# Gated cross-attention block followed by a gated token-shift feed-forward

A Trainium2 kernel in raw Bass, and a series of changes to it. Each change is traced through the code, then its result is given.

The kernel walks blocks of 512 tokens: `step(i, ffn, pre)` runs block i's attention together with the feed-forward of block i-1 and the normalization, queries and maxima of block i+1. The tensor engine forms most products from high and low halves (`PRODUCTS`) into a small set of PSUM banks: three `s_bank` for maxima and scores, three `g_bank` for projections, and `o_bank` and `d_bank` for attention sums, denominators and transposes. The scalar engine copies high parts and applies `Exp`, `Tanh` and `Relu`; the vector and Pool engines make low parts, maxima, residuals and token differences. Every engine has its own instruction stream, and across engines counting semaphores such as `reduced`, `p_full`, `q_lo` and `x2_ready` order accesses to the shared banks and buffers.

## The inputs

The reference program's inputs, by name, type and shape:

~~~text
x: float32 [4, 2048, 512]
ctx_1024: float32 [4, 154, 512]
g_xattn: float32 [1]
g_ffn: float32 [1]
L0_xattn_Wq: float32 [512, 512]
L0_xattn_Wk: float32 [512, 512]
L0_xattn_Wv: float32 [512, 512]
L0_xattn_Wo: float32 [512, 512]
L0_ffn_W_r: float32 [512, 512]
L0_ffn_W_k: float32 [512, 512]
L0_ffn_W_v: float32 [512, 512]
L0_ffn_mu_r: float32 [512]
L0_ffn_mu_k: float32 [512]
~~~

## The kernel

This version passes the check below. Parts that the changes do not touch are left out, as marked.

~~~python
from contextlib import ExitStack
import concourse.bass as bass
from concourse import mybir
F32 = mybir.dt.float32
F32R = mybir.dt.float32r
F16 = mybir.dt.float16
ALU = mybir.AluOpType
ACT = mybir.ActivationFunctionType
AX = mybir.AxisListType
HI, LO = 0, 1
PRODUCTS = ((HI, HI), (HI, LO), (LO, HI))
def flamingo_block(nc, x, ctx_tokens, g_xattn, g_ffn, Wq, Wk, Wv, Wo, W_r, W_k, W_v, mu_r, mu_k, out):
    B, T, D = x.shape
    S = ctx_tokens.shape[1]
    H = 16
    DH = D // H
    P = 128
    C = D // P
    G = H // 4
    N = 512
    TT = N // P
    BLOCKS = B * T // N
    PER_BATCH = T // N
    TAIL = 32
    OVER = P + TAIL - S
    SCALE = float(DH) ** -0.5
    EPS = 1e-5
# ... lines 28 to 30 left out
    k_scratch = nc.dram_tensor("k_scratch", [B, P, 2, G, P], F32, kind="Internal").ap()
    kt_scratch = nc.dram_tensor("kt_scratch", [P, 2, G, B * TAIL], F32, kind="Internal").ap()
    v_scratch = nc.dram_tensor("v_scratch", [B, P, 2, D], F16, kind="Internal").ap()
    vt_scratch = nc.dram_tensor("vt_scratch", [B, TAIL, 2, D], F16, kind="Internal").ap()
    with ExitStack() as ctx:
        def sb(name, shape, dt):
            return ctx.enter_context(nc.sbuf_tensor(name, shape, dt))
        def psum(name):
            return ctx.enter_context(nc.psum_tensor(name, [P, 512], F32))
        def sem(name):
            return ctx.enter_context(nc.semaphore(name))
# ... lines 42 to 126 left out
        diff_ready = sem("diff_ready")
        xk_mixed, xk_hi = sem("xk_mixed"), sem("xk_hi")
        xr_mixed, xr_hi = sem("xr_mixed"), sem("xr_hi")
        xk_lo, xr_lo = ([sem(n + "_lo12"), sem(n + "_lo03")] for n in ("xk", "xr"))
        k_done, relu_ready, k2_ready, k2_hi, k2_lo = (sem(n) for n in ("k_done", "relu_ready", "k2_ready", "k2_hi", "k2_lo"))
        r_done, th_ready, v_done, u_ready, out_ready = (sem(n) for n in ("r_done", "th_ready", "v_done", "u_ready", "out_ready"))
        WO_BANK, Q_BANK = (0, 1, 2, 1), (2, 0, 1, 2)
        K_BANK, R_BANK, V_BANK = (0, 1, 2, 0), (1, 0, 2, 1), (2, 1, 0, 2)
        SCORE_UNITS, MAX_UNITS = G * 5, TT * G + TT
        score_bank = [s_bank[(m + 1) % 3] for m in range(SCORE_UNITS)]
        max_bank = [s_bank[(SCORE_UNITS + n) % 3] for n in range(MAX_UNITS)]
        xT_bank = s_bank + [g_bank[0]]
        x2_bank = [(o_bank, d_bank)[t % 2] for t in range(TT)]
        mT_bank = o_bank
        KV_LOADS = 13
        early = ((Wk, buf1), (Wv, buf2), (Wq, WqT))
        late = ((Wo, WoT), (W_k, WkT2), (W_r, WrT), (W_v, WvT2))
        weights = early + late
        EARLY_UNITS, ALL_UNITS = C * len(early), C * len(weights)
        ring_nat = ring[:, 0:C * D].rearrange("p (c n) -> p c n", c=C)
        def late_units(n):
            return range(EARLY_UNITS + 3 * n, min(EARLY_UNITS + 3 * n + 3, ALL_UNITS))
        def nat_place(u):
            return u % 8 if u < EARLY_UNITS else u % 4
        def nat(u):
            place = nat_place(u)
            return x1[:, place, :] if place < 4 else ring_nat[:, place - 4, :]
        def nat_loads(u):
            return sum(nat_place(v) == nat_place(u) for v in range(u + 1))
        ctx_nat = ring[:, C * D:C * D + 2 * D].rearrange("p (m n) -> p m n", m=2)
        ctx_bank = (o_bank, d_bank)
        TILES, COLUMN = (1, 2, 2), (0, 2 * P, 0)
        FIRST_TILE, FIRST_UNIT = (0, 1, 3), (0, G + 1, 2 * G + 3)
        KV_UNITS = 3 * G + 5
# ... lines 161 to 163 left out
        def x_tile(t, first=False):
            return th[:, :] if first and t == 3 else xa[:, t % 3, :]
        block = ctx.enter_context(nc.Block())
        def wait_lo(eng, pair, i, c):
            later(eng, pair[c in (0, 3)], 2 * i + 1 + c // 2)
        def later(eng, semaphore, value):
            if not isinstance(value, int) or value > 0:
                eng.wait_ge(semaphore, value)
        @block.sync
        def _(sp):
# ... lines 174 to 218 left out
            for col, g in enumerate((g_xattn, g_ffn)):
                sp.dma_start(gate[:, col:col + 1], g.rearrange("(a n) -> a n", a=1).to_broadcast([P, 1])).then_inc(small_loaded, 16)
            for n, m in enumerate((mu_r, mu_k)):
                sp.dma_start(mu[:, n, :], m.rearrange("(c p) -> p c", p=P), allow_slow_non_contiguous=True).then_inc(small_loaded, 16)
# ... lines 223 to 239 left out
            def step(i, ffn, pre):
                if pre:
                    sp.wait_ge(xT_done, (i + 1) * TT)
                    wait_lo(sp, xk_lo, i - 1, 2)
                    load_xa(i + 1, 0)
                    wait_lo(sp, xr_lo, i - 1, 2)
                    load_xa(i + 1, 1)
                    load_xa(i + 1, 2)
                if not ffn:
                    for u in range(EARLY_UNITS + C, ALL_UNITS):
                        load_weight(u)
                    sp.wait_ge(w_transposed, ALL_UNITS)
                for t in range(TT):
                    if t == TT - 1 and pre:
                        sp.wait_ge(xT_done, (i + 1) * TT + 1)
                        load_xa(i + 1, 3)
                    if ffn:
                        store_out(i - 1, t)
                    if t == TT - 1 and pre:
                        load_kv(i + 1)
                    load_x1(i, t)
# ... lines 261 to 269 left out
        def _(pool):
# ... lines 271 to 313 left out
            def difference(i, c):
                if c == 0:
                    pool.wait_ge(x2_ready, i * TT + TT)
                    pool.wait_ge(x2_first, i + 1)
                    later(pool, out_ready, i * TT)
                if c == 3:
                    pool.wait_ge(p_lo, (i + 1) * SCORE_UNITS)
                nc.gpsimd.tensor_tensor(diff[c], x2[:, c, 1:N + 1], x2[:, c, 0:N], ALU.subtract).then_inc(diff_ready, 1)
            def mix_low(i, dst, c, src, hi_ready, lo_ready):
                pool.wait_ge(hi_ready, i * C + c + 1)
                nc.gpsimd.tensor_tensor(dst[:, LO, c, :], src[c], dst[:, HI, c, :].bitcast(F32), ALU.subtract).then_inc(lo_ready[0], 1)
            def q_low(i, g):
                pool.wait_ge(q_copied, i * G + g + 1)
                nc.gpsimd.tensor_tensor(buf4[:, LO, g, :], tmp[:, 0, :], buf4[:, HI, g, :].bitcast(F32), ALU.subtract).then_inc(q_lo, 1)
            def k2_low(i, c):
                pool.wait_ge(k2_hi, i * C + c + 1)
                nc.gpsimd.tensor_tensor(buf1[:, LO, c, :], k2[c % 2], buf1[:, HI, c, :].bitcast(F32), ALU.subtract).then_inc(k2_lo, 1)
            def attn_low(i, g):
                pool.wait_ge(attn_hi, i * G + g + 1)
                nc.gpsimd.tensor_tensor(buf3[:, LO, g, :], tmp[:, 0, :], buf3[:, HI, g, :].bitcast(F32), ALU.subtract).then_inc(attn_lo, 1)
            for t in range(TT):
                norm(0, 0, t)
            for g in range(G):
                q_low(0, g)
            def step(i, ffn, pre):
                if ffn:
                    for c in (1, 2):
                        mix_low(i - 1, buf2, c, diff, xr_hi, xr_lo)
                    for c in range(C):
                        k2_low(i - 1, c)
                for g in range(1, G):
                    attn_low(i, g - 1)
                    if pre:
                        norm(0, i + 1, g - 1)
                attn_low(i, G - 1)
                if pre:
                    norm(0, i + 1, 3)
                for t in range(TT):
                    norm(1, i, t)
                if pre:
                    q_low(i + 1, 0)
                    q_low(i + 1, 1)
                for c in range(C):
                    difference(i, c)
                    if c >= 2 and pre:
                        q_low(i + 1, c)
                for c in (1, 2):
                    mix_low(i, buf3, c, xk32, xk_hi, xk_lo)
            step(0, False, True)
            with pool.Fori(1, BLOCKS - 1) as i:
                step(i, True, True)
            step(BLOCKS - 1, True, False)
            for c in (1, 2):
                mix_low(BLOCKS - 1, buf2, c, diff, xr_hi, xr_lo)
            for c in range(C):
                k2_low(BLOCKS - 1, c)
        @block.scalar
        def _(act):
            def high(dst, src, done):
                nc.scalar.activation(dst, src, ACT.Copy).then_inc(done, 1)
            def weight_high(u):
                act.wait_ge(w_transposed, u + 1)
                high(weights[u // C][1][:, HI, :, P * (u % C):P * (u % C) + P], g_bank[u % 3][:, :].rearrange("p (c n) -> p c n", c=C), w_hi)
            def ctx_high(item):
                for m in range(TILES[item]):
                    col = COLUMN[item] + P * m
                    act.wait_ge(ctx_transposed, FIRST_TILE[item] + m + 1)
                    if item == 2:
                        act.wait_ge(kv_done, G + 1)
                    high(buf3[:, HI, :, col:col + P], ctx_bank[m][:, :].rearrange("p (c n) -> p c n", c=C), ctx_hi)
            def keys_high(item):
                width = P * TILES[item]
                for g in range(G):
                    u = FIRST_UNIT[item] + g
                    act.wait_ge(kv_done, u + 1)
                    if item == 2:
                        act.wait_ge(kv_stored[0], 32)
                    high(buf4[:, HI, g, COLUMN[item]:COLUMN[item] + width], s_bank[u % 3][:, 0:width], kv_hi)
            def values_high(item):
                for m in range(TILES[item]):
                    u = FIRST_UNIT[item] + G + m
                    act.wait_ge(kv_done, u + 1)
                    if item == 0:
                        act.wait_ge(mask_ready, 1)
                        nc.scalar.activation(v_place(0, 0)[:, HI, :], s_bank[u % 3][:, :], ACT.Copy, scale=mask[:, :]).then_inc(kv_hi, 1)
                    else:
                        if item == 2:
                            act.wait_ge(kv_stored[1], 64)
                        high(v_place(item, m)[:, HI, :], s_bank[u % 3][:, :], kv_hi)
# ... lines 403 to 405 left out
            keys_high(0)
            ctx_high(1)
            values_high(0)
            for u in range(2 * C, EARLY_UNITS):
                weight_high(u)
            def norm1(i, t, first=False):
                act.wait_ge(norm_ready[0], i * TT + t + 1)
                nc.scalar.activation(x_tile(t, first), x_tile(t, first), ACT.Identity, bias=nb[:, 0, t:t + 1],
                                     scale=rstd[:, 0, t:t + 1]).then_inc(xn1_ready, 1)
            for t in range(TT):
                norm1(0, t, True)
            act.wait_ge(small_loaded, 64)
            nc.scalar.activation(gate_tanh[:, 0:2], gate[:, 0:2], ACT.Tanh).then_inc(gates_ready, 1)
            keys_high(1)
            ctx_high(2)
            values_high(1)
            keys_high(2)
            values_high(2)
            def norm2(i, t, pre):
                if t >= 2:
                    act.wait_ge(x2_done, i * TT + t - 1)
                elif pre:
                    act.wait_ge(xT_done, (i + 1) * TT + t + 2)
                act.wait_ge(norm_ready[1], i * TT + t + 1)
                nc.scalar.activation(xa[:, 1 + t % 2, :], x1[:, t, :], ACT.Identity, bias=nb[:, 1, t:t + 1],
# ... lines 431 to 435 left out
            def q_high(i, g):
                act.wait_ge(q_done, i * G + g + 1)
                high(buf4[:, HI, g, :], g_bank[Q_BANK[g]][:, :], q_hi)
                if g:
                    act.wait_ge(q_lo, i * G + g)
                else:
                    later(act, attn_lo, i * G)
                high(tmp[:, 0, :], g_bank[Q_BANK[g]][:, :], q_copied)
            def k_relu(i, c):
# ... lines 445 to 449 left out
                else:
                    wait_lo(act, xk_lo, i, 3)
                nc.scalar.activation(k2[c % 2], g_bank[K_BANK[c]][:, :], ACT.Relu).then_inc(relu_ready, 1)
            def k_square(i, c):
# ... lines 454 to 458 left out
            def relu_squared(i, c):
                k_relu(i, c)
                k_square(i, c)
                k2_high(i, c)
            def exps(i, g, n):
                u = i * 5 * G + 5 * g + n
                bank = score_bank[5 * g + n]
                act.wait_ge(scores_done, u + 1)
                if n == 0:
                    if g == 0:
                        wait_lo(act, xk_lo, i - 1, 0)
                        wait_lo(act, xk_lo, i - 1, 1)
                        later(act, xr_mixed, i * C)
                    later(act, av_done, i * G + g)
                nc.scalar.activation(pq[:, n, HI, :], bank[:, :], ACT.Exp, scale=SCALE).then_inc(p_hi, 1)
                m = 5 * g + n
                if m == 1:
                    wait_lo(act, xr_lo, i - 1, 3)
                if m >= 2:
                    act.wait_ge(p_lo, u - 1)
                nc.scalar.activation(p32[m % 2], bank[:, :], ACT.Exp, scale=SCALE).then_inc(p_full, 1)
            def tanh_r(i, t):
                act.wait_ge(r_done, i * TT + t + 1)
                if t:
                    act.wait_ge(out_ready, i * TT + t)
                else:
                    act.wait_ge(k2_lo, (i + 1) * C)
                nc.scalar.activation(th[:, :], g_bank[R_BANK[t]][:, :], ACT.Tanh, scale=0.5).then_inc(th_ready, 1)
            def attn_high(i, g):
                act.wait_ge(attn32_ready, i * G + g + 1)
                high(buf3[:, HI, g, :], tmp[:, 0, :], attn_hi)
            def x2_copy(i, t):
# ... lines 491 to 493 left out
                nc.scalar.activation(x2[:, :, 1 + P * t:1 + P * t + P],
                                     x2_bank[t][:, :].rearrange("p (c n) -> p c n", c=C), ACT.Copy).then_inc(x2_ready, 1)
            def mix_high(i, dst, c, src, mixed_ready, hi_ready):
                act.wait_ge(mixed_ready, i * C + c + 1)
                high(dst[:, HI, c, :], src[c], hi_ready)
# ... lines 499 to 504 left out
            act.wait_ge(kv_stored[1], 64)
            act.wait_ge(kv_stored[2], 64)
            for g in range(G):
                q_high(0, g)
            mT_copy(0)
            def step(i, ffn, pre):
                if ffn:
                    for c in range(C):
                        mix_high(i - 1, buf2, c, diff, xr_mixed, xr_hi)
                else:
                    for u in late_units(0):
                        weight_high(u)
                exps(i, 0, 0)
                exps(i, 0, 1)
                if ffn:
                    relu_squared(i - 1, 0)
                exps(i, 0, 2)
                if ffn:
                    relu_squared(i - 1, 1)
                exps(i, 0, 3)
                exps(i, 0, 4)
                if ffn:
                    relu_squared(i - 1, 2)
                    relu_squared(i - 1, 3)
                else:
                    for u in late_units(1):
                        weight_high(u)
                for g in range(1, G):
                    exps(i, g, 0)
                    exps(i, g, 1)
                    exps(i, g, 2)
                    if ffn:
                        tanh_r(i - 1, g - 1)
                    exps(i, g, 3)
                    exps(i, g, 4)
                    attn_high(i, g - 1)
                    if not ffn:
                        for u in late_units(1 + g):
                            weight_high(u)
                    if g >= 2 and pre:
                        norm1(i + 1, g - 2)
                if pre:
                    norm1(i + 1, 2)
                if ffn:
                    tanh_r(i - 1, TT - 1)
                else:
                    for u in late_units(1 + G):
                        weight_high(u)
                attn_high(i, G - 1)
                if pre:
                    for t in range(3):
                        xT_high(i + 1, t)
                    norm1(i + 1, 3)
                norm2(i, 0, pre)
                if pre:
                    xT_high(i + 1, 3)
                norm2(i, 1, pre)
# ... lines 562 to 589 left out
        def _(dve):
            def low(dst, src, hi, done):
                nc.vector.tensor_tensor(dst, src, hi.bitcast(F32), ALU.subtract).then_inc(done, 1)
            dve.wait_ge(heads_ready, 1)
            nc.vector.tensor_copy(negsel[:, :, :].rearrange("p h s -> p (h s)"), th[:, :]).then_inc(dve_small, 1)
            def weight_low(units):
                for u in units:
                    dve.wait_ge(w_hi, u + 1)
                    wT, cols = weights[u // C][1], slice(P * (u % C), P * (u % C) + P)
                    low(wT[:, LO, :, cols], g_bank[u % 3][:, :].rearrange("p (c n) -> p c n", c=C), wT[:, HI, :, cols], w_lo)
            def ctx_low(item):
                for m in range(TILES[item]):
                    cols = slice(COLUMN[item] + P * m, COLUMN[item] + P * m + P)
                    dve.wait_ge(ctx_hi, FIRST_TILE[item] + m + 1)
                    low(buf3[:, LO, :, cols], ctx_bank[m][:, :].rearrange("p (c n) -> p c n", c=C), buf3[:, HI, :, cols], ctx_lo)
            def keys_low(item):
                cols = slice(COLUMN[item], COLUMN[item] + P * TILES[item])
                for g in range(G):
                    u = FIRST_UNIT[item] + g
                    dve.wait_ge(kv_hi, u + 1)
                    low(buf4[:, LO, g, cols], s_bank[u % 3][:, 0:P * TILES[item]], buf4[:, HI, g, cols], kv_lo)
            def values_low(item):
                for m in range(TILES[item]):
                    u, v = FIRST_UNIT[item] + G + m, v_place(item, m)
                    dve.wait_ge(kv_hi, u + 1)
                    if item == 0:
                        nc.vector.scalar_tensor_tensor(v[:, LO, :], s_bank[u % 3][:, :], mask[:, :], v[:, HI, :],
                                                       ALU.mult, ALU.subtract).then_inc(kv_lo, 1)
                    else:
                        nc.vector.tensor_tensor(v[:, LO, :], s_bank[u % 3][:, :], v[:, HI, :], ALU.subtract).then_inc(kv_lo, 1)
            def moments(which, i, t, src):
                n = i * TT + t + 1
                nc.vector.bn_stats(stats[:, which, t, :], src).then_inc(bn_ready[which], 1)
                dve.wait_ge(bn_ready[which], n)
                nc.vector.tensor_tensor(nm[:, which, t:t + 1], stats[:, which, t, 1:2], stats[:, which, t, 4:5], ALU.add).then_inc(sum_ready[which], 1)
                nc.vector.bn_aggr(mv[:, which, t, :], stats[:, which, t, :]).then_inc(aggr_ready[which], 1)
                dve.wait_ge(aggr_ready[which], n)
                dve.wait_ge(sum_ready[which], n)
                nc.vector.tensor_scalar(nm[:, which, t:t + 1], nm[:, which, t:t + 1], -0.5, None, ALU.mult).then_inc(mean_ready[which], 1)
            def moments1(i, t, first=False):
                dve.wait_ge(xa_loaded[t], 16 * (i + 1))
                moments(0, i, t, x_tile(t, first))
            weight_low(range(2 * C))
            dve.wait_ge(tails_ready, 1)
            nc.vector.reduce_max(mask[:, :], mx[:, 0, 0:B], AX.X).then_inc(mask_ready, 1)
            ctx_low(0)
            keys_low(0)
            ctx_low(1)
            values_low(0)
            weight_low(range(2 * C, EARLY_UNITS))
            for t in range(TT):
                moments1(0, t, True)
            keys_low(1)
            ctx_low(2)
            values_low(1)
            keys_low(2)
            values_low(2)
            dve.wait_ge(gates_ready, 1)
            nc.vector.tensor_scalar(gate[:, 2:3], gate_tanh[:, 0:1], 1.0, None, ALU.mult).then_inc(dve_small, 1)
            nc.vector.tensor_scalar(gate[:, 3:4], gate_tanh[:, 1:2], 0.5, None, ALU.mult).then_inc(dve_small, 1)
            dve.wait_ge(dve_small, 3)
            dve.wait_ge(consts_ready, 1)
            dve.wait_ge(small_loaded, 64)
            def xT_low(i, t):
                dve.wait_ge(xT_hi, i * TT + t + 1)
# ... lines 655 to 657 left out
            def reduce_max(i, n):
                if n == 0:
                    later(dve, mT_done, i)
                dve.wait_ge(max_done, i * MAX_UNITS + n + 1)
                g, t = n // (TT + 1), n % (TT + 1)
                if t < TT:
                    nc.vector.reduce_max(mm[:, t, 4 * g:4 * g + 4], max_bank[n][:, :].rearrange("p (h s) -> p h s", h=4), AX.X).then_inc(reduced, 1)
                else:
                    nc.vector.reduce_max(mx[:, :, 4 * g:4 * g + 4], max_bank[n][:, :].rearrange("p (t h s) -> p t h s", t=TT, h=4), AX.X).then_inc(reduced, 1)
            def whole_max(i):
                dve.wait_ge(reduced, (i + 1) * MAX_UNITS)
                nc.vector.tensor_tensor(mm[:, :, 0:H], mm[:, :, 0:H], mx[:, :, :], ALU.max).then_inc(mm_ready, 1)
            def p_low(i, g, n):
                dve.wait_ge(p_full, i * 5 * G + 5 * g + n + 1)
                nc.vector.tensor_tensor(pq[:, n, LO, :], p32[(5 * g + n) % 2], pq[:, n, HI, :], ALU.subtract).then_inc(p_lo, 1)
            def attend(i, g):
                dve.wait_ge(av_done, i * G + g + 1)
                if g:
                    dve.wait_ge(attn_lo, i * G + g)
                nc.vector.reciprocal(tmp[:, 0, :], d_bank[:, :]).then_inc(recip_ready, 1)
                dve.wait_ge(recip_ready, i * G + g + 1)
                nc.vector.tensor_tensor(tmp[:, 0, :], o_bank[:, :], tmp[:, 0, :], ALU.mult).then_inc(attn32_ready, 1)
            def output(i, t):
                dve.wait_ge(th_ready, i * TT + t + 1)
                dve.wait_ge(v_done, i * TT + t + 1)
                nc.vector.scalar_tensor_tensor(th[:, :], th[:, :], 1.0, g_bank[V_BANK[t]][:, :], ALU.add, ALU.mult).then_inc(u_ready, 1)
                dve.wait_ge(u_ready, i * TT + t + 1)
                nc.vector.scalar_tensor_tensor(x1[:, t, :], th[:, :], gate[:, 3:4], x1[:, t, :], ALU.mult, ALU.add).then_inc(out_ready, 1)
            def residual(i, t):
                dve.wait_ge(x1_loaded[t], 16 * (i + 1))
                dve.wait_ge(wo_done, i * TT + t + 1)
                nc.vector.scalar_tensor_tensor(x1[:, t, :], g_bank[WO_BANK[t]][:, :], gate[:, 2:3], x1[:, t, :], ALU.mult, ALU.add).then_inc(x1_ready, 1)
                dve.wait_ge(x1_ready, i * TT + t + 1)
                moments(1, i, t, x1[:, t, :])
            def first_column(i):
                dve.wait_ge(av_done, (i + 1) * G)
                dve.wait_ge(p_lo, (i + 1) * 5 * G)
                later(dve, carry_ready, i)
                nc.vector.tensor_scalar(x2[:, :, 0], carry[:, :], flag[:, bass.ds(i, 1)], None, ALU.mult).then_inc(x2_first, 1)
            def keep_carry(i):
                dve.wait_ge(x2_ready, (i + 1) * TT)
                dve.wait_ge(x2_first, i + 1)
                nc.vector.tensor_copy(carry[:, :], x2[:, :, N]).then_inc(carry_ready, 1)
            def mix_k(i, c, pre):
                dve.wait_ge(diff_ready, i * C + c + 1)
                if c == 2 and pre:
                    dve.wait_ge(xT_done, (i + 2) * TT)
                if c == 3:
                    dve.wait_ge(*((q_lo, (i + 2) * G) if pre else (attn_lo, (i + 1) * G)))
                nc.vector.scalar_tensor_tensor(xk32[c], diff[c], mu[:, 1, c:c + 1], x2[:, c, 0:N], ALU.mult, ALU.add).then_inc(xk_mixed, 1)
            def mix_r(i, c):
                dve.wait_ge(xk_mixed, i * C + c + 1)
                nc.vector.scalar_tensor_tensor(diff[c], diff[c], mu[:, 0, c:c + 1], x2[:, c, 0:N], ALU.mult, ALU.add).then_inc(xr_mixed, 1)
            def mix_low(i, dst, c, src, hi_ready, lo_ready):
                dve.wait_ge(hi_ready, i * C + c + 1)
                low(dst[:, LO, c, :], src[c], dst[:, HI, c, :], lo_ready[1])
            def xk(i, pre):
                for c in range(3):
                    mix_k(i, c, pre)
                mix_low(i, buf3, 0, xk32, xk_hi, xk_lo)
                mix_k(i, 3, pre)
                mix_low(i, buf3, 3, xk32, xk_hi, xk_lo)
            def xr(i):
                for c in range(C):
                    mix_r(i, c)
                for c in (0, 3):
                    mix_low(i, buf2, c, diff, xr_hi, xr_lo)
            for t in range(TT):
                xT_low(0, t)
            for n in range(MAX_UNITS):
                reduce_max(0, n)
            whole_max(0)
            def step(i, ffn, pre):
                if ffn:
                    xr(i - 1)
                else:
                    weight_low(late_units(0))
                for n in range(5):
                    p_low(i, 0, n)
                if not ffn:
                    weight_low(late_units(1))
                if ffn:
                    dve.wait_ge(k2_lo, i * C)
                for g in range(1, G):
                    p_low(i, g, 0)
                    p_low(i, g, 1)
                    p_low(i, g, 2)
                    attend(i, g - 1)
                    p_low(i, g, 3)
                    p_low(i, g, 4)
                    if ffn:
                        output(i - 1, g - 1)
                    else:
                        weight_low(late_units(1 + g))
                    if pre:
                        moments1(i + 1, g - 1)
                attend(i, G - 1)
                if ffn:
                    output(i - 1, TT - 1)
                else:
                    weight_low(late_units(1 + G))
                first_column(i)
                if pre:
                    for t in range(3):
                        xT_low(i + 1, t)
                    moments1(i + 1, 3)
                for t in range(TT):
                    if t == TT - 1 and pre:
                        xT_low(i + 1, 3)
                    residual(i, t)
                if pre:
                    for n in range(MAX_UNITS):
                        reduce_max(i + 1, n)
                    whole_max(i + 1)
                keep_carry(i)
                xk(i, pre)
# ... lines 774 to 781 left out
        def _(pe):
# ... lines 783 to 794 left out
            def cols(n):
                return slice(P * n, P * n + P)
            def weights_transposed(units):
                for u in units:
                    pe.wait_ge(nat_loaded[nat_place(u)], 16 * nat_loads(u))
                    if EARLY_UNITS <= u < EARLY_UNITS + 3:
                        pe.wait_ge(q_copied, 2 + u - EARLY_UNITS)
                    elif u >= 3:
                        pe.wait_ge(w_lo, u - 2)
                    transposed(g_bank[u % 3], [nat(u)[:, cols(c)] for c in range(C)]).then_inc(w_transposed, 1)
# ... lines 805 to 809 left out
            def keys(item):
                first, width = COLUMN[item], P * TILES[item]
                pe.wait_ge(ctx_lo, FIRST_TILE[item] + TILES[item])
                for g in range(G):
                    u = FIRST_UNIT[item] + g
                    later(pe, kv_lo, u - 2)
                    product(s_bank[u % 3][:, 0:width], lambda s, c: buf1[:, s, c, cols(g)],
                            lambda m, c: buf3[:, m, c, first:first + width], C).then_inc(kv_done, 1)
            def context_values(item):
                for m in range(TILES[item]):
# ... lines 820 to 836 left out
            def xT(i, t, first=False):
                pe.wait_ge(xn1_ready, i * TT + t + 1)
                transposed(xT_bank[t], [x_tile(t, first)[:, cols(c)] for c in range(C)]).then_inc(xT_done, 1)
            def maximum(i, n):
                g, t = n // (TT + 1), n % (TT + 1)
                if n == 0:
                    pe.wait_ge(kv_loaded, 16 * KV_LOADS * (i + 1))
                if t == 0:
                    pe.wait_ge(q_hi, i * G + g + 1)
                if n >= 3:
                    pe.wait_ge(reduced, i * MAX_UNITS + n - 2)
                else:
                    later(pe, p_full, i * SCORE_UNITS)
                bank = max_bank[n]
                if t < TT:
                    ins = nc.tensor.matmul(bank[:, :], buf4[:, HI, g, cols(t)], k_pad[:, HI, g, :, :].rearrange("p j s -> p (j s)"),
                                           start=True, stop=True)
                else:
                    for e in range(TT):
                        ins = nc.tensor.matmul(bank[:, cols(e)], buf4[:, HI, g, cols(e)],
                                               k_tail[:, HI, g, :, :].rearrange("p j s -> p (j s)"), start=True, stop=True)
                ins.then_inc(max_done, 1)
            def query(i, g):
                def before(c):
                    n = (TT + 1) * (g - 1) + c - 1
                    if n >= 0:
                        maximum(i, n)
                if g == 0:
                    pe.wait_ge(xT_lo, (i + 1) * TT)
                product(g_bank[Q_BANK[g]][:, :], lambda s, c: WqT[:, s, c, cols(g)], lambda m, c: buf1[:, m, c, :], C,
                        before).then_inc(q_done, 1)
                before(C)
            def maxima_left(i):
                for n in range((TT + 1) * (G - 1) - 1, MAX_UNITS):
                    maximum(i, n)
            def maxima_transposed(i):
                pe.wait_ge(mm_ready, i + 1)
                later(pe, x2_ready, i * TT - 1)
                transposed(mT_bank, [mm[:, t, :] for t in range(TT)]).then_inc(mT_done, 1)
            def score(i, g, n):
                for k, (s, q) in enumerate(PRODUCTS):
                    keys = k_pad[:, s, g, n, :] if n < 4 else k_tail[:, s, g, :, :].rearrange("p j s -> p (j s)")
                    nc.tensor.matmul(score_bank[5 * g + n][:, :], keys, buf4[:, q, g, :], start=k == 0, stop=False)
            def less_maximum(g, n):
                if n < 4:
                    shift = negsel[:, 4 * g + n, 0:1].to_broadcast([P, P])
                else:
                    shift = negsel[:, 4 * g:4 * g + 4, :].rearrange("p h s -> p (h s)")
                nc.tensor.matmul(score_bank[5 * g + n][:, :], shift, mT[:, :], start=False, stop=True).then_inc(scores_done, 1)
            def first_scores(i):
                pe.wait_ge(q_lo, (i + 1) * G)
                for n in range(3):
                    if n == 2:
                        maxima_transposed(i)
                    pe.wait_ge(reduced, (i + 1) * MAX_UNITS - 2 + n)
                    score(i, 0, n)
                pe.wait_ge(mT_ready, i + 1)
                for n in range(3):
                    less_maximum(0, n)
            def scores(i, g, units):
                for n in units:
                    pe.wait_ge(p_full, i * SCORE_UNITS + 5 * g + n - 2)
                    score(i, g, n)
                    less_maximum(g, n)
            def values(i, g):
                pe.wait_ge(p_lo, i * SCORE_UNITS + 5 * g + 5)
                later(pe, attn32_ready, i * G + g)
                if g == 0:
                    later(pe, x2_ready, i * TT)
                for n in range(2):
                    for k, (s, q) in enumerate(PRODUCTS):
                        for j in range(4):
                            v = v_main[:, s, DH * (4 * g + j):DH * (4 * g + j + 1)] if n == 0 else v_tail[:, s, g, j, :]
                            nc.tensor.matmul(o_bank[DH * j:DH * j + DH, :], v, pq[:, 4 if n else j, q, :],
                                             start=(n, k) == (0, 0), stop=(n, k) == (1, 2))
                for n in range(2):
                    for q in (HI, LO):
                        for j in range(4):
                            one = ones_main[:, :] if n == 0 else ones_tail[:, j, :]
                            ins = nc.tensor.matmul(d_bank[DH * j:DH * j + DH, :], one, pq[:, 4 if n else j, q, :],
                                                   start=(n, q) == (0, HI), stop=(n, q) == (1, LO))
                ins.then_inc(av_done, 1)
            def project(i, t):
                def whole(c):
                    if t == 0:
                        pe.wait_ge(attn_lo, i * G + c + 1)
                product(g_bank[WO_BANK[t]][:, :], lambda s, c: buf3[:, s, c, cols(t)], lambda m, c: WoT[:, m, c, :], C, whole).then_inc(wo_done, 1)
            def x2_transposed(i, t):
                pe.wait_ge(xn2_ready, i * TT + t + 1)
                if t < 2:
                    pe.wait_ge(attn32_ready, (i + 1) * G)
                else:
                    pe.wait_ge(x2_ready, i * TT + t - 1)
                transposed(x2_bank[t], [xa[:, 1 + t % 2, cols(c)] for c in range(C)]).then_inc(x2_done, 1)
            def ffn_k(i, outs, queries=True):
                for c in outs:
                    if c == 3:
                        pe.wait_ge(relu_ready, i * C + 1)
                    elif queries:
                        pe.wait_ge(q_copied, (i + 1) * G + c + 2)
                for e in range(C):
                    wait_lo(pe, xk_lo, i, e)
                    for c in outs:
                        for n, (s, m) in enumerate(PRODUCTS):
                            ins = nc.tensor.matmul(g_bank[K_BANK[c]][:, :], WkT2[:, s, e, cols(c)], buf3[:, m, e, :],
                                                   start=(e, n) == (0, 0), stop=(e, n) == (C - 1, len(PRODUCTS) - 1))
                        if e == C - 1:
                            ins.then_inc(k_done, 1)
            def ffn_r(i, t):
                if t == 0:
                    wait_lo(pe, xr_lo, i, 2)
                    wait_lo(pe, xr_lo, i, 3)
                pe.wait_ge(*((relu_ready, i * C + 2), (relu_ready, i * C + 4), (u_ready, i * TT + 1), (u_ready, i * TT + 2))[t])
                product(g_bank[R_BANK[t]][:, :], lambda s, c: buf2[:, s, c, cols(t)], lambda m, c: WrT[:, m, c, :], C).then_inc(r_done, 1)
            def ffn_v(i, t):
                if t == 0:
                    pe.wait_ge(k2_lo, (i + 1) * C)
                pe.wait_ge(*((relu_ready, i * C + 3), (th_ready, i * TT + 1), (th_ready, i * TT + 2), (th_ready, i * TT + 3))[t])
                product(g_bank[V_BANK[t]][:, :], lambda s, c: buf1[:, s, c, cols(t)], lambda m, c: WvT2[:, m, c, :], C).then_inc(v_done, 1)
            pe.wait_ge(kv_lo, KV_UNITS)
            pe.wait_ge(w_lo, EARLY_UNITS)
            for t in range(TT):
                xT(0, t, True)
            for g in range(G):
                if g == 3:
                    pe.wait_ge(q_copied, 1)
                query(0, g)
            maxima_left(0)
            def step(i, ffn, pre):
                if not ffn:
                    weights_transposed(late_units(0))
                first_scores(i)
                if ffn:
                    ffn_k(i - 1, (0, 1, 2))
                scores(i, 0, (3, 4))
                if ffn:
                    ffn_k(i - 1, (3,))
                else:
                    weights_transposed(late_units(1))
                for g in range(1, G):
                    scores(i, g, (0, 1, 2))
                    values(i, g - 1)
                    if ffn:
                        ffn_r(i - 1, g - 1)
                    scores(i, g, (3, 4))
                    if ffn:
                        ffn_v(i - 1, g - 1)
                    else:
                        weights_transposed(late_units(1 + g))
                if ffn:
                    ffn_r(i - 1, TT - 1)
                values(i, G - 1)
                if ffn:
                    ffn_v(i - 1, TT - 1)
                else:
                    weights_transposed(late_units(1 + G))
                if pre:
                    for t in range(3):
                        xT(i + 1, t)
                for t in range(TT):
                    if t < 3 and ffn:
                        pe.wait_ge(*((u_ready, i * TT - 1), (th_ready, i * TT), (u_ready, i * TT))[t])
                    elif t == 0:
                        pe.wait_ge(w_lo, ALL_UNITS)
                    if t == 3:
                        if pre:
                            pe.wait_ge(x1_ready, i * TT + 1)
                            xT(i + 1, 3)
                        pe.wait_ge(x1_ready, i * TT + 2)
                    project(i, t)
                x2_transposed(i, 0)
                x2_transposed(i, 1)
                for g in range(G):
                    if pre:
                        pe.wait_ge(*((x1_ready, i * TT + 3), (xT_lo, (i + 2) * TT), (x1_ready, i * TT + 4), (q_copied, (i + 1) * G + 1))[g])
                        query(i + 1, g)
                    if g < 2:
                        x2_transposed(i, 2 + g)
                if pre:
                    maxima_left(i + 1)
            step(0, False, True)
            with pe.Fori(1, BLOCKS - 1) as i:
                step(i, True, True)
            step(BLOCKS - 1, True, False)
            pe.wait_ge(x1_ready, BLOCKS * TT)
            ffn_k(BLOCKS - 1, (0, 1, 2), queries=False)
            ffn_k(BLOCKS - 1, (3,))
            for t in range(TT):
                ffn_r(BLOCKS - 1, t)
                ffn_v(BLOCKS - 1, t)
NAMES = ("x", "ctx_1024", "g_xattn", "g_ffn", "L0_xattn_Wq", "L0_xattn_Wk", "L0_xattn_Wv", "L0_xattn_Wo",
         "L0_ffn_W_r", "L0_ffn_W_k", "L0_ffn_W_v", "L0_ffn_mu_r", "L0_ffn_mu_k")
def kernel(**inputs):
    import numpy as np
    import concourse.bacc as bacc
    from concourse.bass_utils import run_bass_kernel_spmd
    nc = bacc.Bacc("TRN2", target_bir_lowering=False, num_devices=1)
    arrays, args = {}, []
    for name in NAMES:
        a = np.ascontiguousarray(inputs[name])
        arrays[f"in_{name}"] = a
        args.append(nc.dram_tensor(f"in_{name}", a.shape, mybir.dt.from_np(a.dtype), kind="ExternalInput").ap())
    out = nc.dram_tensor("out_0", arrays["in_x"].shape, F32, kind="ExternalOutput").ap()
    flamingo_block(nc, *args, out)
    return run_bass_kernel_spmd(nc, [arrays], core_ids=[0]).results[0]["out_0"]
~~~

## The check

Each version is built for the chip and then run in the instruction-level simulator with its race detector on. The run must end, and the outputs must be finite and agree with the reference within bounds. A version can fail by a data race (a PSUM bank conflict among them), a semaphore race, a deadlock, NaN or inf, wrong values, a read of memory that it has not written, or a refusal by the build. The simulator fills memory that was never written with NaN and refuses most reads of bytes that still belong to an earlier tile.

## Change 1, to the kernel above

~~~diff
--- before.py
+++ after.py
@@ -133,7 +133,7 @@
         WO_BANK, Q_BANK = (0, 1, 2, 1), (2, 0, 1, 2)
         K_BANK, R_BANK, V_BANK = (0, 1, 2, 0), (1, 0, 2, 1), (2, 1, 0, 2)
         SCORE_UNITS, MAX_UNITS = G * 5, TT * G + TT
-        score_bank = [s_bank[(m + 1) % 3] for m in range(SCORE_UNITS)]
+        score_bank = [d_bank] + [s_bank[m % 3] for m in range(1, SCORE_UNITS)]
         max_bank = [s_bank[(SCORE_UNITS + n) % 3] for n in range(MAX_UNITS)]
         xT_bank = s_bank + [g_bank[0]]
         x2_bank = [(o_bank, d_bank)[t % 2] for t in range(TT)]
@@ -412,12 +412,12 @@
                 act.wait_ge(norm_ready[0], i * TT + t + 1)
                 nc.scalar.activation(x_tile(t, first), x_tile(t, first), ACT.Identity, bias=nb[:, 0, t:t + 1],
                                      scale=rstd[:, 0, t:t + 1]).then_inc(xn1_ready, 1)
-            for t in range(TT):
-                norm1(0, t, True)
             act.wait_ge(small_loaded, 64)
             nc.scalar.activation(gate_tanh[:, 0:2], gate[:, 0:2], ACT.Tanh).then_inc(gates_ready, 1)
             keys_high(1)
             ctx_high(2)
+            for t in range(TT):
+                norm1(0, t, True)
             values_high(1)
             keys_high(2)
             values_high(2)
@@ -630,17 +630,17 @@
                 dve.wait_ge(xa_loaded[t], 16 * (i + 1))
                 moments(0, i, t, x_tile(t, first))
             weight_low(range(2 * C))
+            ctx_low(0)
+            keys_low(0)
             dve.wait_ge(tails_ready, 1)
             nc.vector.reduce_max(mask[:, :], mx[:, 0, 0:B], AX.X).then_inc(mask_ready, 1)
-            ctx_low(0)
-            keys_low(0)
             ctx_low(1)
             values_low(0)
             weight_low(range(2 * C, EARLY_UNITS))
+            keys_low(1)
+            ctx_low(2)
             for t in range(TT):
                 moments1(0, t, True)
-            keys_low(1)
-            ctx_low(2)
             values_low(1)
             keys_low(2)
             values_low(2)
@@ -674,6 +674,8 @@
                 dve.wait_ge(av_done, i * G + g + 1)
                 if g:
                     dve.wait_ge(attn_lo, i * G + g)
+                else:
+                    dve.wait_ge(q_lo, (i + 1) * G)
                 nc.vector.reciprocal(tmp[:, 0, :], d_bank[:, :]).then_inc(recip_ready, 1)
                 dve.wait_ge(recip_ready, i * G + g + 1)
                 nc.vector.tensor_tensor(tmp[:, 0, :], o_bank[:, :], tmp[:, 0, :], ALU.mult).then_inc(attn32_ready, 1)
@@ -712,9 +714,13 @@
                 dve.wait_ge(hi_ready, i * C + c + 1)
                 low(dst[:, LO, c, :], src[c], dst[:, HI, c, :], lo_ready[1])
             def xk(i, pre):
-                for c in range(3):
-                    mix_k(i, c, pre)
-                mix_low(i, buf3, 0, xk32, xk_hi, xk_lo)
+                mix_k(i, 0, pre)
+                if not pre:
+                    mix_low(i, buf3, 0, xk32, xk_hi, xk_lo)
+                mix_k(i, 1, pre)
+                mix_k(i, 2, pre)
+                if pre:
+                    mix_low(i, buf3, 0, xk32, xk_hi, xk_lo)
                 mix_k(i, 3, pre)
                 mix_low(i, buf3, 3, xk32, xk_hi, xk_lo)
             def xr(i):
@@ -869,6 +875,10 @@
             def maxima_left(i):
                 for n in range((TT + 1) * (G - 1) - 1, MAX_UNITS):
                     maximum(i, n)
+                    if n == MAX_UNITS - 4:
+                        pe.wait_ge(q_lo, i * G + 1)
+                        later(pe, x2_ready, i * TT)
+                        score(i, 0, 0)
             def maxima_transposed(i):
                 pe.wait_ge(mm_ready, i + 1)
                 later(pe, x2_ready, i * TT - 1)
@@ -884,16 +894,16 @@
                     shift = negsel[:, 4 * g:4 * g + 4, :].rearrange("p h s -> p (h s)")
                 nc.tensor.matmul(score_bank[5 * g + n][:, :], shift, mT[:, :], start=False, stop=True).then_inc(scores_done, 1)
             def first_scores(i):
-                pe.wait_ge(q_lo, (i + 1) * G)
-                for n in range(3):
-                    if n == 2:
-                        maxima_transposed(i)
-                    pe.wait_ge(reduced, (i + 1) * MAX_UNITS - 2 + n)
+                for n in (1, 2):
+                    pe.wait_ge(reduced, (i + 1) * MAX_UNITS - 3 + n)
                     score(i, 0, n)
+                maxima_transposed(i)
+                score(i, 0, 3)
                 pe.wait_ge(mT_ready, i + 1)
-                for n in range(3):
+                for n in range(4):
                     less_maximum(0, n)
             def scores(i, g, units):
+                pe.wait_ge(q_lo, i * G + g + 1)
                 for n in units:
                     pe.wait_ge(p_full, i * SCORE_UNITS + 5 * g + n - 2)
                     score(i, g, n)
@@ -968,7 +978,7 @@
                 first_scores(i)
                 if ffn:
                     ffn_k(i - 1, (0, 1, 2))
-                scores(i, 0, (3, 4))
+                scores(i, 0, (4,))
                 if ffn:
                     ffn_k(i - 1, (3,))
                 else:
@@ -1021,9 +1031,8 @@
             pe.wait_ge(x1_ready, BLOCKS * TT)
             ffn_k(BLOCKS - 1, (0, 1, 2), queries=False)
             ffn_k(BLOCKS - 1, (3,))
-            for t in range(TT):
-                ffn_r(BLOCKS - 1, t)
-                ffn_v(BLOCKS - 1, t)
+            for part, t in ((ffn_r, 0), (ffn_r, 1), (ffn_v, 0), (ffn_v, 1), (ffn_r, 2), (ffn_v, 2), (ffn_r, 3), (ffn_v, 3)):
+                part(BLOCKS - 1, t)
 NAMES = ("x", "ctx_1024", "g_xattn", "g_ffn", "L0_xattn_Wq", "L0_xattn_Wk", "L0_xattn_Wv", "L0_xattn_Wo",
          "L0_ffn_W_r", "L0_ffn_W_k", "L0_ffn_W_v", "L0_ffn_mu_r", "L0_ffn_mu_k")
 def kernel(**inputs):
~~~

The change moves score unit 0 to `d_bank` and issues it inside `maxima_left`, issues unit 3 in `first_scores`, narrows the `q_lo` waits and reorders prologue and tail work. Two things are to be checked: whether `d_bank` is free when unit 0 starts and untouched until `less_maximum` closes its group, and whether units 1 to 4 overwrite each `s_bank` only after its last reader.

Unit 0 follows `later(pe, x2_ready, i * TT)`. That count means all four `x2` copies of the preceding block are complete, including both out of `d_bank`. In block 0 the bank's last readers are the `ctx_low` subtractions; `pe.wait_ge(kv_lo, KV_UNITS)` needs the 17th increment, which the vector queue, strict FIFO by the Trainium skill's PSUM page, reaches after `ctx_low(2)`. Until `less_maximum(0, 0)`, PE writes only `s_bank`, `g_bank` and `o_bank`, so the group survives. `values(i, 0)` retakes `d_bank` after five `p_lo`.

Maximum n sits in `s_bank[(20 + n) % 3]`: 17 in bank 1, 18 in bank 2, 19 in bank 0. Unit 1 takes bank 1 at 18 reductions, unit 2 bank 2 at 19. Unit 3 takes bank 0 after `mm_ready`, posted behind all 20. Unit 4 reuses bank 1 after `p_full` 2, unit 1's second `Exp`.

Each `scores` call waits for its own group's `q_lo`, and `attend` waits for all four before writing `tmp`. In the prologue `moments1` and `norm1` both move behind `ctx_low(2)` and `ctx_high(2)`. Each tail call keeps its bank wait.

Verdict: it passes the check.

Result: the version passed the check.

## Change 2, on top of change 1

~~~diff
--- before.py
+++ after.py
@@ -674,8 +674,6 @@
                 dve.wait_ge(av_done, i * G + g + 1)
                 if g:
                     dve.wait_ge(attn_lo, i * G + g)
-                else:
-                    dve.wait_ge(q_lo, (i + 1) * G)
                 nc.vector.reciprocal(tmp[:, 0, :], d_bank[:, :]).then_inc(recip_ready, 1)
                 dve.wait_ge(recip_ready, i * G + g + 1)
                 nc.vector.tensor_tensor(tmp[:, 0, :], o_bank[:, :], tmp[:, 0, :], ALU.mult).then_inc(attn32_ready, 1)
~~~

The change removes the wait on `q_lo` that `attend` makes for group 0 before it writes the reciprocal into `tmp`. Two things are to be checked: whether in the first block every `q_low` read of `tmp` is ordered before `attend(0, 0)` overwrites it, and whether in later blocks the `q_lo` wait in the preceding block's `mix_k` gives that same order.

In block 0 Pool runs `q_low(0, g)` for four groups, each reading `tmp[:, 0, :]` and posting `q_lo`. `attend(0, 0)` now waits only for `av_done` at 1 before `nc.vector.reciprocal(tmp[:, 0, :], d_bank[:, :])`. That count comes from `values(0, 0)`, issued after `scores(0, 1, (0, 1, 2))`, where PE asked for `q_lo` at 2. The scalar engine asked for 3 in `q_high(0, 3)` before refilling `tmp`, and its later `exps` reach the vector engine through `p_full`.

Three reads are therefore ordered. The fourth, `q_low(0, 3)`, raises `q_lo` to 4, a count PE first requests in `scores(0, 3, ...)`, after `values(0, 0)`. The reciprocal can overwrite `tmp` while Pool still subtracts from it, so the low half of group 3's queries can be computed from reciprocals: a data race.

For later blocks, `mix_k(i, 3, pre)` with `pre` true waits for `q_lo` at (i + 2) * 4. That covers all four reads of block i+1 on the vector engine itself, ahead of `attend(i + 1, 0)`. Block 0 has no preceding `mix_k`, so there the order is missing.

Verdict: it fails with a data race.

Result: the version failed with a data race.

~~~text
RaceCondition: Single-core race (core 0)
WRITE(tmp) without proper synchronization with prior op READ(tmp) which is Pool instruction #41, but this WRITE is only synchronized with Pool instructions through #40.
Prior Instruction I-448 :  PL TensorTensor wait:S[q_copied]>=4 out=[dt.float32r@buf4_set+3584:[[4096, 128], [1, 512]]] in=[dt.float32@tmp_set:[[1024, 128], [1, 512]], dt.float32@buf4_set+1536:[[4096, 128], [1, 512]]] op=AluOpType.subtract  update:S[q_lo]++1
Current Instruction I-1759 : DVE Reciprocal wait:S[av_done]>=1 out=[dt.float32@tmp_set:[[1024, 128], [1, 512]]] in=[dt.float32@d_bank_set:[[512, 128], [1, 512]]]  update:S[recip_ready]++1
~~~

## Change 3, to the kernel above

This one passes the check and is taken as given; later changes start from it.

~~~diff
--- before.py
+++ after.py
@@ -133,7 +133,7 @@
         WO_BANK, Q_BANK = (0, 1, 2, 1), (2, 0, 1, 2)
         K_BANK, R_BANK, V_BANK = (0, 1, 2, 0), (1, 0, 2, 1), (2, 1, 0, 2)
         SCORE_UNITS, MAX_UNITS = G * 5, TT * G + TT
-        score_bank = [s_bank[(m + 1) % 3] for m in range(SCORE_UNITS)]
+        score_bank = [d_bank] + [s_bank[m % 3] for m in range(1, SCORE_UNITS)]
         max_bank = [s_bank[(SCORE_UNITS + n) % 3] for n in range(MAX_UNITS)]
         xT_bank = s_bank + [g_bank[0]]
         x2_bank = [(o_bank, d_bank)[t % 2] for t in range(TT)]
@@ -369,6 +369,8 @@
                 k2_low(BLOCKS - 1, c)
         @block.scalar
         def _(act):
+            act.wait_ge(small_loaded, 64)
+            nc.scalar.activation(gate_tanh[:, 0:2], gate[:, 0:2], ACT.Tanh).then_inc(gates_ready, 1)
             def high(dst, src, done):
                 nc.scalar.activation(dst, src, ACT.Copy).then_inc(done, 1)
             def weight_high(u):
@@ -414,8 +416,6 @@
                                      scale=rstd[:, 0, t:t + 1]).then_inc(xn1_ready, 1)
             for t in range(TT):
                 norm1(0, t, True)
-            act.wait_ge(small_loaded, 64)
-            nc.scalar.activation(gate_tanh[:, 0:2], gate[:, 0:2], ACT.Tanh).then_inc(gates_ready, 1)
             keys_high(1)
             ctx_high(2)
             values_high(1)
@@ -511,9 +511,6 @@
                 if ffn:
                     for c in range(C):
                         mix_high(i - 1, buf2, c, diff, xr_mixed, xr_hi)
-                else:
-                    for u in late_units(0):
-                        weight_high(u)
                 exps(i, 0, 0)
                 exps(i, 0, 1)
                 if ffn:
@@ -527,7 +524,7 @@
                     relu_squared(i - 1, 2)
                     relu_squared(i - 1, 3)
                 else:
-                    for u in late_units(1):
+                    for u in range(EARLY_UNITS, EARLY_UNITS + C):
                         weight_high(u)
                 for g in range(1, G):
                     exps(i, g, 0)
@@ -539,7 +536,7 @@
                     exps(i, g, 4)
                     attn_high(i, g - 1)
                     if not ffn:
-                        for u in late_units(1 + g):
+                        for u in range(EARLY_UNITS + C * g, EARLY_UNITS + C * g + C):
                             weight_high(u)
                     if g >= 2 and pre:
                         norm1(i + 1, g - 2)
@@ -547,9 +544,6 @@
                     norm1(i + 1, 2)
                 if ffn:
                     tanh_r(i - 1, TT - 1)
-                else:
-                    for u in late_units(1 + G):
-                        weight_high(u)
                 attn_high(i, G - 1)
                 if pre:
                     for t in range(3):
@@ -730,12 +724,10 @@
             def step(i, ffn, pre):
                 if ffn:
                     xr(i - 1)
-                else:
-                    weight_low(late_units(0))
                 for n in range(5):
                     p_low(i, 0, n)
                 if not ffn:
-                    weight_low(late_units(1))
+                    weight_low(range(EARLY_UNITS, EARLY_UNITS + C))
                 if ffn:
                     dve.wait_ge(k2_lo, i * C)
                 for g in range(1, G):
@@ -748,14 +740,12 @@
                     if ffn:
                         output(i - 1, g - 1)
                     else:
-                        weight_low(late_units(1 + g))
+                        weight_low(range(EARLY_UNITS + C * g, EARLY_UNITS + C * g + C))
                     if pre:
                         moments1(i + 1, g - 1)
                 attend(i, G - 1)
                 if ffn:
                     output(i - 1, TT - 1)
-                else:
-                    weight_low(late_units(1 + G))
                 first_column(i)
                 if pre:
                     for t in range(3):
@@ -963,8 +953,6 @@
                 query(0, g)
             maxima_left(0)
             def step(i, ffn, pre):
-                if not ffn:
-                    weights_transposed(late_units(0))
                 first_scores(i)
                 if ffn:
                     ffn_k(i - 1, (0, 1, 2))
@@ -972,7 +960,7 @@
                 if ffn:
                     ffn_k(i - 1, (3,))
                 else:
-                    weights_transposed(late_units(1))
+                    weights_transposed(range(EARLY_UNITS, EARLY_UNITS + C))
                 for g in range(1, G):
                     scores(i, g, (0, 1, 2))
                     values(i, g - 1)
@@ -982,14 +970,12 @@
                     if ffn:
                         ffn_v(i - 1, g - 1)
                     else:
-                        weights_transposed(late_units(1 + g))
+                        weights_transposed(range(EARLY_UNITS + C * g, EARLY_UNITS + C * g + C))
                 if ffn:
                     ffn_r(i - 1, TT - 1)
                 values(i, G - 1)
                 if ffn:
                     ffn_v(i - 1, TT - 1)
-                else:
-                    weights_transposed(late_units(1 + G))
                 if pre:
                     for t in range(3):
                         xT(i + 1, t)
~~~

## Change 4, on top of change 3

~~~diff
--- before.py
+++ after.py
@@ -133,7 +133,7 @@
         WO_BANK, Q_BANK = (0, 1, 2, 1), (2, 0, 1, 2)
         K_BANK, R_BANK, V_BANK = (0, 1, 2, 0), (1, 0, 2, 1), (2, 1, 0, 2)
         SCORE_UNITS, MAX_UNITS = G * 5, TT * G + TT
-        score_bank = [d_bank] + [s_bank[m % 3] for m in range(1, SCORE_UNITS)]
+        score_bank = [s_bank[(m + 1) % 3] for m in range(SCORE_UNITS)]
         max_bank = [s_bank[(SCORE_UNITS + n) % 3] for n in range(MAX_UNITS)]
         xT_bank = s_bank + [g_bank[0]]
         x2_bank = [(o_bank, d_bank)[t % 2] for t in range(TT)]
@@ -144,8 +144,6 @@
         weights = early + late
         EARLY_UNITS, ALL_UNITS = C * len(early), C * len(weights)
         ring_nat = ring[:, 0:C * D].rearrange("p (c n) -> p c n", c=C)
-        def late_units(n):
-            return range(EARLY_UNITS + 3 * n, min(EARLY_UNITS + 3 * n + 3, ALL_UNITS))
         def nat_place(u):
             return u % 8 if u < EARLY_UNITS else u % 4
         def nat(u):
~~~

The change returns every score unit to the three-bank `s_bank` rotation and deletes the helper `late_units`. Two things are to be checked: whether the `reduced` and `p_full` waits in `first_scores` and `scores` cover the last reader of each bank under that rotation, and whether every loop over late weight units names its range without `late_units`.

Unit m now uses `s_bank[(m + 1) % 3]`, and maximum n uses `s_bank[(20 + n) % 3]`. The last maxima are 17 in bank 1, 18 in bank 2 and 19 in bank 0. `first_scores` waits with `(i + 1) * MAX_UNITS - 2 + n`: 18 reductions before unit 0 in bank 1, 19 before unit 1 in bank 2, 20 before unit 2 in bank 0. Each count includes the maximum that the unit overwrites. `maxima_transposed` writes `o_bank`, and `less_maximum` closes the three groups before unit 3.

From unit 3 on, `scores` waits for `p_full` at m - 2 within the block, so unit m - 3 has finished its second `Exp`, the last read of the same bank. The next writers, the `xT` transposes, follow `values(i, 3)`, which waits for all 20 `p_lo` of the block; maxima 0 to 2 of the next block wait for all 20 `p_full`.

The kernel called `late_units` at four places each on the scalar, vector and tensor engines. The version it starts from replaced or dropped those twelve calls: `range(EARLY_UNITS, EARLY_UNITS + C)` names 12 to 15, and the loop over g = 1, 2, 3 names 16 to 27. These sixteen units plus twelve early ones supply the 28 that `pe.wait_ge(w_lo, ALL_UNITS)` requires.

Verdict: it passes the check.

Result: the version passed the check.
